# A change to a kernel

A Trainium2 kernel in raw Bass. Each change is traced through the code before it is run; then its result is given, and at the end why.

## The inputs

The reference program's inputs, by name, type and shape:

~~~text
x: float32 [1250, 768]
src: int32 [41250]
dst: int32 [41250]
L0_gnn_Wsrc: float32 [2, 768, 768]
L0_gnn_bsrc: float32 [2, 768]
L0_gnn_Wdst: float32 [2, 768, 768]
L0_gnn_bdst: float32 [2, 768]
L0_gnn_attn: float32 [2, 8, 96]
L0_gnn_ln_w: float32 [2, 768]
L0_gnn_ln_b: float32 [2, 768]
L0_gnn_on_w: float32 [768]
L0_gnn_on_b: float32 [768]
L0_mix_W_qkv: float32 [768, 2304]
L0_mix_b_qkv: float32 [2304]
L0_mix_W_out: float32 [768, 768]
L0_mix_b_out: float32 [768]
L0_ffn_in_weight: float32 [384, 768]
L0_ffn_in_bias: float32 [384]
L0_ffn_out_weight: float32 [384, 768]
~~~

## The kernel

This version passes the check below. Parts that the changes do not touch are left out, as marked.

~~~python
from contextlib import ExitStack, contextmanager
import concourse.bass as bass
from concourse import mybir
F32, BF16, I32 = mybir.dt.float32, mybir.dt.bfloat16, mybir.dt.int32
ALU, ACT, AX = mybir.AluOpType, mybir.ActivationFunctionType, mybir.AxisListType
P = 128
N, D, E = 1250, 768, 41250
LAYERS, H = 2, 8
HD = D // H
NT = -(-N // P)
FULL = N // P
LAST = N - FULL * P
KC = D // P
HALF = D // 2
HK = P // H
# ... lines 16 to 18 left out
TX = H * HX
HM = 4
HH = H // HM
G = 4
ME = G * P
TILE_BITS = 7
UNROLL = 4
S = 32
QS = P // S
# ... lines 28 to 30 left out
NM = -(-TILES // G)
# ... lines 32 to 35 left out
SP_ROWS = SPLIT * S
# ... lines 37 to 75 left out
def rows_of(ap, t):
    return ap[:, bass.ds(t, 1), :].rearrange("p o d -> p (o d)")
def over(ap, n):
    return ap.unsqueeze(1).broadcast_to([ap.shape[0], n, ap.shape[1]])
ROOT_SEED, ROOT_STEPS = float(0x5f3759df), 3
class Norm:
# ... lines 82 to 94 left out
    def vector(self, dve, data, gain=None, offset=None):
# ... lines 96 to 102 left out
    def scales(self, step):
# ... lines 104 to 108 left out
        step(dve.tensor_tensor(self.dev[:], means, self.mean[:].unsqueeze(2).broadcast_to([P, n, 4]), ALU.subtract))
# ... lines 110 to 120 left out
    def apply(self, dve, data, gain, offset):
        if gain is None:
            with dve.Fori(0, NT) as t:
                dve.tensor_scalar(rows_of(data, t), rows_of(data, t), self.mean[:, bass.ds(t, 1)], self.rstd[:, bass.ds(t, 1)],
                                  ALU.subtract, ALU.mult).then_inc(self.applied, 1)
            dve.wait_ge(self.applied, NT)
        else:
            with dve.Fori(0, NT) as t:
                dve.scalar_tensor_tensor(rows_of(data, t), rows_of(data, t), self.mean[:, bass.ds(t, 1)], gain[:],
                                         ALU.subtract, ALU.mult).then_inc(self.applied, 1)
            with dve.Fori(0, NT) as t:
                dve.wait_ge(self.applied, t + 1)
                dve.scalar_tensor_tensor(rows_of(data, t), rows_of(data, t), self.rstd[:, bass.ds(t, 1)], offset[:],
                                         ALU.mult, ALU.add).then_inc(self.applied, 1)
            dve.wait_ge(self.applied, 2 * NT)
def sort_edges(src, dst, nc, iota_p, src_pad, dst_pad, unsorted, src_raw, dst_raw, **_):
    C = RAW // ME
    with nc.If(nc.values_load(unsorted[0:1, 0:1], min_val=0, max_val=E) > 0):
        with ExitStack() as ctx:
# ... lines 140 to 155 left out
            with nc.Block() as block:
                @block.sync
                def _(sp):
# ... lines 159 to 165 left out
                    with sp.Fori(0, C) as c:
                        sp.wait_ge(row_free, c + 1)
                        sp.dma_start(row_i[:], destinations[bass.ds(c, 1), :].broadcast_to([P, ME])).then_inc(row_loaded, 16)
                    with sp.Fori(0, C) as c:
                        sp.wait_ge(row_free, c + (C + 1))
                        sp.dma_start(row_i[:], destinations[bass.ds(c, 1), :].broadcast_to([P, ME])).then_inc(row_loaded, 16)
                        sp.wait_ge(place_seen, c + 1)
                        for raw, to in zip((src_raw, dst_raw), ends):
                            sp.dma_start(to[:], raw[bass.ds(c * ME, ME)].rearrange("(j p) -> p j", p=P),
                                         allow_slow_non_contiguous=True).then_inc(ends_loaded, 16)
                @block.gpsimd
                def _(pool):
# ... lines 178 to 180 left out
                    with pool.Fori(0, C) as c:
# ... lines 182 to 184 left out
                        for pad, what in zip((src_pad, dst_pad), ends):
                            for j in range(G):
                                pool.indirect_dma_start(pad.rearrange("(e o) -> e o", o=1), bass.IndirectOffsetOnAxis(place[:, j:j + 1], 0),
# ... lines 188 to 246 left out
def persistent(nc, sb):
    def dram(name, shape, dtype=F32):
        return nc.dram_tensor(name, shape, dtype).ap()
    return dict(
# ... lines 251 to 257 left out
        head_mask=sb("head_mask", [P, H]),
# ... lines 259 to 261 left out
        src_index=sb("src_index", [P, NM + UNROLL, G], I32),
# ... lines 263 to 271 left out
        dst_pad=dram("dst_pad", [E + ME], I32),
        local_rows=dram("local_rows", [NM, G, P], BF16),
        run_flags=dram("run_flags", [NM, G, 2 * P], BF16),
        global_rows=dram("global_rows", [2 + SLOTS * P]),
        block_list=dram("block_list", [SLOTS], I32),
        table=dram("table", [NT * P, TX]),
        x_mix=dram("x_mix", [P, NT * D]),
    )
def by_head(ap):
    return ap.rearrange("p (g h r) -> p h g r", h=H, r=QUAD)
BANKS = 4
SCANS = 4
ADDS = 2 * G
EXPS = 1 + G
TAIL = 3
JOINED, ALONE = ((0, 1), (2, 3)), (4, 5)
LOOPS = (NM - TAIL) // UNROLL
assert LOOPS * UNROLL + TAIL == NM
def landed(layer, b, rounds):
    return 16 * G * (layer * len(range(b, NM, UNROLL)) + rounds)
def places_of(nc, engine, places, m, macros, count=NS):
    return nc.values_load_multi_w_load_instructions(places[0:1, bass.ds(m * G, macros * G)], engines=(engine,), min_val=0, max_val=count - 1,
                                                    skip_runtime_bounds_check_because="a count of the blocks before the last one, or a spare one")[1]
def macro(i, k):
    return i * UNROLL + k, k % UNROLL, i + k // UNROLL
AT_SIGNALS = ("cleared", "index_ready", "index_seen", "place_ready", "turned_done", "bent", "heads_done", "scanned", "raised", "dropped",
              "turned_back", "weights_ready", "lined_ready", "spread_ready", "totalled", "added", "firsts", "merge_ready", "merged",
              "merge_seen", "joined")
def attend_signals(nc):
    return [nc.alloc_semaphore("at_" + s) for s in (*AT_SIGNALS, *(f"{s}{b}" for s in ("local_loaded", "flags_loaded", "gathered") for b in range(UNROLL)))]
class Ahead:
    def __init__(self, nc, sb):
        self.room = sb("ah_room", [P, 2 * G * TX])
        self.w_src, self.w_loaded = self.room[:, 0:KC * D].rearrange("p (c n) -> p c n", c=KC), nc.alloc_semaphore("ah_w_loaded")
        self.rows = [self.room[:, b * G * TX:(b + 1) * G * TX].rearrange("p (j x) -> p j x", j=G) for b in range(2)]
        self.place = [sb(f"ah_place{b}", [SP_ROWS, ME], BF16) for b in range(2)]
        self.index = [sb(f"ah_index{b}", [P, G], I32) for b in range(UNROLL)]
        self.attn_rows, self.attn_size, self.attn_sign = sb("ah_attn_rows", [KC, P]), sb("ah_attn_size", [P, KC]), sb("ah_attn_sign", [P, KC])
        self.cont_b, self.ends = sb("ah_cont_b", [P, 1], BF16), sb("ah_ends", [P, 2])
        self.pair_sign, self.sign_mask = sb("ah_pair_sign", [P, KC]), sb("ah_sign_mask", [P, KC, H])
def attend(layer, ahead, sums, table, local_rows, run_flags, src_index, dst_local, first_dst, still_first, block_of, sum_of,
           iota_row, split_of, ident, head_rows, quarter_mask, dst_rows, sems, nc, **_):
    with ExitStack() as ctx:
        def sb(name, shape, dtype=F32):
            return ctx.enter_context(nc.sbuf_tensor(f"{name}_{layer}", shape, dtype))
        def psum(name):
            return ctx.enter_context(nc.psum_tensor(f"{name}_{layer}", [P, BANK], F32))
        rows = [*ahead.rows, *(sb(f"at_rows{b}", [P, G, TX])[:] for b in range(2, UNROLL))]
        index, attn_size, pair_sign, sign_mask = ahead.index, ahead.attn_size, ahead.pair_sign, ahead.sign_mask
        place = [*ahead.place, *(sb(f"at_place{b}", [SP_ROWS, ME], BF16) for b in range(2, UNROLL))]
        relu = [sb(f"at_relu{c}", [P, ME]) for c in range(KC)]
        flags = [sb(f"at_flags{b}", [P, 2, P], BF16) for b in range(UNROLL)]
        left = [sb(f"at_left{b}", [P, P]) for b in range(2)]
        right, shifted = sb("at_right", [P, P]), sb("at_shifted", [P, P])
        rise, drop, first_max = sb("at_rise", [P, 1]), sb("at_drop", [P, G * HH]), sb("at_first_max", [P, 1])
        weight = sb("at_weight", [P, G * H])
        factor = [sb(f"at_factor{b}", [P, G, HH]) for b in range(2)]
        lined = sb("at_lined", [P, G, S])
        spread = sb("at_spread", [P, G, H, S])
        reached, known, apart = sb("at_reached", [P, 1]), sb("at_known", [P, 1]), sb("at_apart", [P, 1])
        cont, single, cont_b, ends = sb("at_cont", [P, 1]), sb("at_single", [P, 1]), ahead.cont_b, ahead.ends
        gap, merge = sb("at_gap", [P, 2, G * HH]), sb("at_merge", [P, G, 2, HH])
        scaled = [[spread[:].rearrange("p j h d -> p (j h d)")[:, (j * HH + k) * HW:(j * HH + k + 1) * HW] for k in range(HH)] for j in range(G - 1)]
        turned = [psum(f"at_turned{c}") for c in range(BANKS)]
        heads = psum("at_heads")
        back = psum("at_back")
        total = [psum(f"at_total{b}") for b in range(2)]
        (cleared, index_ready, index_seen, place_ready, turned_done, bent, heads_done, scanned, raised, dropped, turned_back, weights_ready,
         lined_ready, spread_ready, totalled, added, firsts, merge_ready, merged, merge_seen, joined) = sems[0:len(AT_SIGNALS)]
        local_loaded, flags_loaded, gathered = (
            sems[len(AT_SIGNALS) + k * UNROLL:len(AT_SIGNALS) + (k + 1) * UNROLL] for k in range(3))
        def chunk(b, c):
            return (b * KC + c) % BANKS
        def head_row(j):
            return heads[j * S:j * S + H, 0:P]
        def part(j):
            return total[j // 2][:, j % 2 * HH * HX:(j % 2 + 1) * HH * HX].rearrange("p (k d) -> p k d", k=HH)
        with nc.Block() as block:
            @block.sync
            def _(sp):
# ... lines 352 to 359 stand in the diff
                    sp.wait_ge(scanned, m * SCANS + (SCANS + 2))
                    load_flags(m + UNROLL, b)
                for b in range(UNROLL):
                    load_flags(b, b)
                    if b > 1:
                        load_local(b, b)
                with sp.Fori(0, LOOPS - 1) as i:
                    for b in range(UNROLL):
                        reload(i * UNROLL + b, b)
                for m in range((LOOPS - 1) * UNROLL, NM - UNROLL):
                    reload(m, m % UNROLL)
            @block.gpsimd
            def _(pool):
                def gather(m, b, paced=True):
                    pool.wait_ge(index_ready, m + 1)
                    for j in range(G):
                        if paced and j == 2:
                            pool.wait_ge(scanned, (m - 3) * SCANS + 2 * SCANS)
                        if paced and j == 3:
                            pool.wait_ge(spread_ready, m - 2)
                        pool.sem_inc(index_seen, 1)
                        pool.indirect_dma_start(rows[b][:, j, :], None, table,
                                                bass.IndirectOffsetOnAxis(index[b][:, j:j + 1], 0)).then_inc(gathered[b], 16)
                for b in range(2, UNROLL):
                    gather(b, b, paced=False)
                with pool.Fori(1, LOOPS) as i:
                    for b in range(UNROLL):
                        gather(i * UNROLL + b, b)
                for m in range(LOOPS * UNROLL, NM):
                    gather(m, m % UNROLL)
                for b in range(UNROLL):
                    pool.wait_ge(gathered[b], landed(layer, b, len(range(b, NM, UNROLL))))
            @block.scalar
            def _(act):
                def bend(m, b, c, first=False):
                    if not first:
                        act.wait_ge(heads_done, m)
                    act.wait_ge(turned_done, m * KC + (c + 1))
                    act.activation(relu[c][:], turned[chunk(b, c)][:], ACT.Relu, scale=attn_size[:, c:c + 1]).then_inc(bent, 1)
                def drops(m, b):
                    act.wait_ge(scanned, m * SCANS + (SCANS + 2))
                    act.activation(rise[:], left[(b + 1) % 2][:, P - 1:P], ACT.Identity, bias=right[:, 0:1], scale=-1.0).then_inc(raised, 1)
                    act.wait_ge(raised, m + 2)
                    act.activation(drop[:], quarter_mask[:, 0], ACT.Relu, scale=rise[:]).then_inc(dropped, 1)
                def weights(m):
                    act.wait_ge(turned_back, 2 * m + 1)
                    act.activation(weight[:].rearrange("p (j h) -> p j h", j=G), back[:, 0:P].rearrange("p (j r) -> p j r", j=G)[:, :, 0:H],
                                   ACT.Exp).then_inc(weights_ready, 1)
                def factors(m, b):
                    act.wait_ge(turned_back, 2 * m + 2)
                    for j in range(G):
                        act.activation(factor[b % 2][:, j, :], heads[:, P + j * HH:P + (j + 1) * HH], ACT.Exp,
                                       scale=first_dst[:, bass.ds(m * G + j, 1)]).then_inc(weights_ready, 1)
                def slot(turn, head, first=False, fresh=False):
                    if turn:
                        bend(turn[0], turn[1], 0, first)
                        bend(turn[0], turn[1], 1, first)
                    if head:
                        drops(head[0], head[1])
                        weights(head[0])
                    if turn:
                        bend(turn[0], turn[1], 2, first)
                        bend(turn[0], turn[1], 3, first)
                        bend(turn[0], turn[1], 4, first)
                    if head:
                        factors(head[0], head[1])
                    if turn:
                        bend(turn[0], turn[1], 5, first)
                act.sem_inc(bent, BANKS)
                slot(macro(0, 0), None, first=True)
                slot(macro(0, 1), macro(0, 0))
                with act.Fori(0, LOOPS) as i:
                    for b in range(UNROLL):
                        slot(macro(i, b + 2), macro(i, b + 1))
                slot(macro(LOOPS, 2), macro(LOOPS, 1))
                slot(None, macro(LOOPS, 2))
                act.wait_ge(merged, 1)
                for j in range(1, G):
                    act.activation(merge[:, j], back[:, 0:2 * G * HH].rearrange("p (s j k) -> p j s k", s=2, j=G)[:, j], ACT.Exp,
                                   scale=first_dst[:, j:j + 1]).then_inc(merge_seen, 1)
            @block.tensor
            def _(pe):
                def turn_chunk(m, b, round, at, c):
                    if c == 0:
                        pe.wait_ge(gathered[b], landed(layer, b, round + 1))
                        pe.wait_ge(place_ready, m + 1)
                    pe.wait_ge(bent, m * KC + (c + 1))
                    for j in range(G):
                        into = turned[chunk(b, c)][:, j * P:(j + 1) * P]
                        pe.matmul(into, dst_rows[:, bass.ds(at[j], 1), c * P:(c + 1) * P].rearrange("p o d -> p (o d)"),
                                  place[b][:, j * P:(j + 1) * P], start=True, stop=False)
                        last = pe.matmul(into, rows[b][:, j, c * P:(c + 1) * P], ident[:],
                                         is_transpose=True, start=False, stop=True)
                    last.then_inc(turned_done, 1)
                def sum_heads(m, b):
                    pe.wait_ge(scanned, m * SCANS + SCANS)
                    pe.wait_ge(weights_ready, m * EXPS + EXPS)
                    for j in range(G):
                        pe.matmul(head_row(j), rows[b][:, j, D + 1::QUAD], ident[:], start=True, stop=False)
                    for c in ALONE:
                        pe.wait_ge(bent, m * KC + (BANKS + c + 1))
                        for j in range(G):
                            pe.matmul(head_row(j), sign_mask[:, c, :], relu[c][:, j * P:(j + 1) * P], start=False, stop=False)
                    for k, (_, c) in enumerate(JOINED):
                        pe.wait_ge(joined, m * len(JOINED) + (k + 1))
                        for j in range(G):
                            last = pe.matmul(head_row(j), sign_mask[:, c, :], relu[c][:, j * P:(j + 1) * P], start=False, stop=c == JOINED[-1][1])
                    last.then_inc(heads_done, 1)
                def turn_back(m):
                    pe.wait_ge(weights_ready, m * EXPS + EXPS)
                    pe.wait_ge(scanned, m * SCANS + (SCANS + 3))
                    pe.transpose(back[:, 0:P], shifted[:], ident[:]).then_inc(turned_back, 1)
                def sum_drops(m):
                    pe.wait_ge(dropped, m + 1)
                    pe.matmul(heads[:, P:P + G * HH], head_rows[:], drop[:], start=True, stop=True).then_inc(turned_back, 1)
                def messages(m, b, pair):
                    if pair == 0:
                        pe.wait_ge(spread_ready, m + 1)
                    pe.wait_ge(added, m * ADDS + (pair + 1) * ADDS // 2)
                    for j in (2 * pair, 2 * pair + 1):
                        for h in range(H):
                            last = pe.matmul(part(j)[h % HM * S:(h % HM + 1) * S, h // HM, :], spread[:, j, h, :],
                                             rows[b][:, j, :].rearrange("p (g h r) -> p h g r", h=H, r=QUAD)[:, h], start=True, stop=True)
                    last.then_inc(totalled, 1)
                def slot(turn, head, message):
                    if turn:
                        at = places_of(nc, mybir.EngineType.PE, block_of, turn[0], 1)
                    if message:
                        for pair in range(2):
                            messages(message[0], message[1], pair)
                    if head:
                        sum_heads(head[0], head[1])
                    if turn:
                        for c in range(3):
                            turn_chunk(*turn, at, c)
                    if head:
                        turn_back(head[0])
                    if turn:
                        for c in range(3, 5):
                            turn_chunk(*turn, at, c)
                    if head:
                        sum_drops(head[0])
                    if turn:
                        turn_chunk(*turn, at, 5)
                pe.sem_inc(weights_ready, EXPS)
                pe.sem_inc(added, ADDS)
                slot(macro(0, 0), None, None)
                slot(macro(0, 1), macro(0, 0), None)
                for i in range(LOOPS):
                    for b in range(UNROLL):
                        slot(macro(i, b + 2), macro(i, b + 1), macro(i, b))
                slot(macro(LOOPS, 2), macro(LOOPS, 1), macro(LOOPS, 0))
                slot(None, macro(LOOPS, 2), macro(LOOPS, 1))
                slot(None, None, macro(LOOPS, 2))
                pe.wait_ge(merge_ready, 1)
                pe.matmul(back[:, 0:2 * G * HH], head_rows[:], gap[:].rearrange("p s k -> p (s k)"), start=True, stop=True).then_inc(merged, 1)
            @block.vector
            def _(dve):
                def build_place(m, b, round):
                    dve.wait_ge(local_loaded[b], 16 * (round + 1))
                    dve.tensor_scalar(place[b][:], place[b][:], split_of[0:SP_ROWS], None, ALU.is_equal).then_inc(place_ready, 1)
                def line_up(m, fresh):
                    if not fresh:
                        dve.wait_ge(spread_ready, m)
                    dve.tensor_tensor(lined[:], over(iota_row[:, 0:S], G),
                                      rows_of(dst_local, m).unsqueeze(2).broadcast_to([P, G, S]), ALU.is_equal).then_inc(lined_ready, 1)
                def join(m):
                    for from_, c in JOINED:
                        dve.wait_ge(bent, m * KC + (BANKS + c + 1))
                        dve.scalar_tensor_tensor(relu[c][:], relu[from_][:], pair_sign[:, c:c + 1], relu[c][:], ALU.mult, ALU.add).then_inc(joined, 1)
# ... lines 530 to 536 stand in the diff
                    dve.wait_ge(scanned, m * SCANS + (SCANS + 1))
                    dve.tensor_tensor_scan(right[:, ::-1], flags[b][:, 1, ::-1], left[b % 2][:, ::-1], -FAR, ALU.add, ALU.max).then_inc(scanned, 1)
                def shift(m):
                    dve.wait_ge(scanned, m * SCANS + (SCANS + 2))
                    dve.tensor_tensor(shifted[:], heads[:, 0:P], right[:], ALU.subtract).then_inc(scanned, 1)
                def first_maximum(m):
                    dve.scalar_tensor_tensor(first_max[:], right[:, 0:1], still_first[:, bass.ds(m, 1)], first_max[:], ALU.add, ALU.max).then_inc(scanned, 1)
                def spread_out(m, b):
                    dve.wait_ge(lined_ready, m + 1)
                    dve.wait_ge(weights_ready, m * EXPS + (EXPS + 1))
                    dve.tensor_tensor(spread[:], lined[:].unsqueeze(2).broadcast_to([P, G, H, S]),
                                      weight[:].rearrange("p (j h) -> p j h", j=G).unsqueeze(3).broadcast_to([P, G, H, S]), ALU.mult).then_inc(spread_ready, 1)
                def add_total(m, b, j, at):
                    dve.wait_ge(totalled, m * 2 + (j // 2 + 1))
                    if j == 0:
                        dve.wait_ge(weights_ready, m * EXPS + 2 * EXPS)
                        dve.wait_ge(added, m * ADDS + ADDS)
                    into = sums[:, bass.ds(at[j], 1), :].rearrange("p o (k d) -> p (o k) d", k=HH)
                    for k in range(HH):
                        dve.scalar_tensor_tensor(into[:, k], into[:, k], factor[b % 2][:, j, k:k + 1], part(j)[:, k, 0:HW],
                                                 ALU.mult, ALU.add).then_inc(added, 1)
                def copy_index(m, b):
                    dve.tensor_copy(index[b][:], rows_of(src_index, m)).then_inc(index_ready, 1)
                def slot(head, message, after=None, fresh=False, more=False):
                    if message:
                        at = places_of(nc, mybir.EngineType.DVE, sum_of, message[0], 1, NS + G - 1)
                    if head:
                        line_up(head[0], fresh)
                        join(head[0])
                    if message:
                        for j in range(G):
                            add_total(message[0], message[1], j, at)
                    if more:
                        copy_index(message[0] + UNROLL, message[1])
                    if head:
                        scan_left(*head)
                        scan_right(head[0], head[1])
                        shift(head[0])
                        first_maximum(head[0])
                    if after:
                        build_place(*after)
                    if head:
                        spread_out(head[0], head[1])
                dve.memset(heads[:, 0:P], 0.0).then_inc(cleared, 1)
                dve.memset(left[1][:], -FAR).then_inc(cleared, 1)
                dve.memset(first_max[:], -FAR).then_inc(cleared, 1)
                dve.wait_ge(cleared, 3)
                dve.sem_inc(scanned, SCANS)
                dve.sem_inc(raised, 1)
                step = Link(dve, firsts)
                step(dve.memset(known[:], 0.0))
                step(dve.tensor_copy(cont[:], cont_b[:]))
                step(dve.tensor_tensor(single[:], ends[:, 0:1], ends[:, 1:2], ALU.not_equal))
                step(dve.tensor_scalar(single[:], single[:], -FAR, None, ALU.mult))
                slot(None, None, macro(0, 2))
                slot(macro(0, 0), None, None, fresh=True)
                with dve.Fori(0, LOOPS) as i:
                    for b in range(UNROLL):
                        slot(macro(i, b + 1), macro(i, b), macro(i, b + 3), more=True)
                slot(macro(LOOPS, 1), macro(LOOPS, 0))
                slot(macro(LOOPS, 2), macro(LOOPS, 1))
                dve.wait_ge(scanned, NM * SCANS + SCANS)
                carry = left[(NM - 1) % 2]
                for j in range(1, G):
                    here, there = slice((j - 1) * S, j * S), slice(j * S, (j + 1) * S)
                    if j == 1:
                        step(dve.tensor_copy(reached[there], carry[here, P - 1:P]))
                    else:
                        step(dve.scalar_tensor_tensor(apart[here], known[here], single[here], carry[here, P - 1:P], ALU.add, ALU.max))
                        step(dve.tensor_copy(reached[there], apart[here]))
                    step(dve.tensor_tensor(known[there], reached[there], cont[there], ALU.add))
                step(dve.tensor_tensor(apart[:], known[:], first_max[:], ALU.subtract))
                step(dve.tensor_scalar(gap[:].rearrange("p s k -> p (s k)"), quarter_mask[:].rearrange("p s k -> p (s k)"), apart[:], 0.0, ALU.mult, ALU.max))
                dve.sem_inc(merge_ready, 1)
                slot(None, macro(LOOPS, 2))
                at = places_of(nc, mybir.EngineType.DVE, block_of, 0, 1)
                dve.wait_ge(merge_seen, G - 1)
                dve.wait_ge(added, NM * ADDS + ADDS)
                for j in range(1, G):
                    spare = sums[:, NS + j - 1, :].rearrange("p (k d) -> p k d", k=HH)
                    for k in range(HH):
                        dve.tensor_scalar(scaled[j - 1][k], spare[:, k], merge[:, j, 0, k:k + 1], None, ALU.mult).then_inc(firsts, 1)
                step.at += HH * (G - 1)
                for j in range(1, G):
                    into = sums[:, bass.ds(at[j], 1), :].rearrange("p o (k d) -> p (o k) d", k=HH)
                    dve.wait_ge(firsts, step.at)
                    for k in range(HH):
                        dve.scalar_tensor_tensor(into[:, k], into[:, k], merge[:, j, 1, k:k + 1], scaled[j - 1][k], ALU.mult, ALU.add).then_inc(firsts, 1)
                    step.at += HH
                dve.wait_ge(firsts, step.at)
PARTS = ((0, 3), (3, 3), (6, 4))
W_KV = 2 * D
CUT = -(-NT * P // 3)
CUTS = [(at, min(CUT, NT * P - at)) for at in range(0, NT * P, CUT)]
assert CUT <= BANK
def load_and_mix(keep, x, src, dst, W_qkv, b_qkv, nodes_t, kv, wq, q_bias, wq_loaded, q_bias_loaded, nc, nodes, ident, iota_p, node_of, iota_row,
                 row_valid, head_mask, head_rows, quarter_mask, src_pad, dst_pad, unsorted, **_):
    with ExitStack() as ctx:
        sb = allocator(nc, ctx)
        w = [sb(f"mx_w{s}", [P, KC, D]) for s in range(2)]
        kv_bias = sb("mx_kv_bias", [P, W_KV])
        key, key_low, key_phi = sb("mx_key", [P, D]), sb("mx_key_low", [P, D]), [sb(f"mx_key_phi{b}", [P, D]) for b in range(2)]
        value = [sb(f"mx_value{b}", [P, PAIRS, P + 1]) for b in range(2)]
        head_of = sb("mx_head_of", [P, HM])
        zeros = sb("mx_zeros", [1, ME], I32)
        here_i, next_i = sb("mx_here_i", [EP, ER], I32), sb("mx_next_i", [EP, ER], I32)
        here, after, falls = sb("mx_here", [EP, ER]), sb("mx_after", [EP, ER]), sb("mx_falls", [EP, ER])
        count, ones = sb("mx_count", [EP, 1]), sb("mx_ones", [EP, P])
        shift = sb("mx_shift", [P, NT])
        turned = ctx.enter_context(nc.psum_tensor("mx_turned", [P, 2 * BANK], F32))
        key_ps = ctx.enter_context(nc.psum_tensor("mx_key_ps", [P, 2, BANK], F32))
        value_ps = ctx.enter_context(nc.psum_tensor("mx_value_ps", [P, 2, BANK], F32))
        kv_ps = ctx.enter_context(nc.psum_tensor("mx_kv_ps", [P, 2, BANK], F32))
        falls_ps = kv_ps[:, 0, BANK - 1:BANK]
        (kv_bias_loaded, made, pad_zero, zeros_made, masked, pairs_loaded, padded, counted, summed, checked, stats_done, scaled, node_ready,
         turned_done, turned_copied, key_done, key_taken, low_ready, exp_done, value_done, value_taken, kv_in, kv_done, kv_taken, order,
         cleared) = keep(["mx_" + s for s in (
             "kv_bias_loaded", "made", "pad_zero", "zeros_made", "masked", "pairs_loaded", "padded", "counted", "summed", "checked", "stats_done",
             "scaled", "node_ready", "turned_done", "turned_copied", "key_done", "key_taken", "low_ready", "exp_done", "value_done",
             "value_taken", "kv_in", "kv_done", "kv_taken", "order", "cleared")])
        x_loaded = keep([f"mx_x_loaded{g}" for g in range(len(PARTS))])
        w_loaded = keep([f"mx_w_loaded{s}" for s in range(2)])
        norms = [Norm(sb, f"mx_norm{g}", (stats_done, order, None), n) for g, (_, n) in enumerate(PARTS)]
        with nc.Block() as block:
            @block.sync
            def _(sp):
                def load_x(g):
                    first, last = PARTS[g][0], min(sum(PARTS[g]), FULL)
                    sp.dma_start(nodes[:, first:last, :], x[first * P:last * P, :].rearrange("(t p) d -> p t d", p=P)).then_inc(x_loaded[g], 16)
                def load_w(s):
# ... lines 667 to 670 left out
                sp.dma_start(kv_bias[:], b_qkv[D:].rearrange("(o n) -> o n", o=1).broadcast_to([P, W_KV])).then_inc(kv_bias_loaded, 16)
# ... lines 672 to 679 left out
            def _(pool):
# ... lines 681 to 689 left out
                for q in range(QS):
                    pool.wait_ge(made, 5 + q)
                    pool.iota(node_of[q * S:(q + 1) * S], [[0, 1]], base=0, channel_multiplier=1,
# ... lines 693 to 697 left out
            def _(act):
# ... lines 699 to 712 left out
                act.dma_start(next_i[0:EP - 1, :], bass.AP(dst.tensor, 1, [[ER, EP - 1], [1, ER]])).then_inc(pairs_loaded, 16)
                act.dma_start(next_i[EP - 1:EP, 0:ER - 1], bass.AP(dst.tensor, E - ER + 1, [[ER, 1], [1, ER - 1]])).then_inc(pairs_loaded, 16)
# ... lines 715 to 772 left out
            def _(dve):
# ... lines 774 to 792 left out
                def make_masks():
# ... lines 794 to 800 left out
                    dve.tensor_copy(head_rows[:].rearrange("p (m d) -> p m d", m=HM), head_of[:].unsqueeze(2).broadcast_to([P, HM, S])).then_inc(masked, 1)
# ... lines 802 to 833 left out
                for b in range(2):
                    dve.memset(value[b][:, :, P:], 1.0).then_inc(cleared, 1)
                dve.memset(kv[:], 0.0).then_inc(cleared, 1)
                dve.wait_ge(cleared, 3)
# ... lines 838 to 851 left out
def mix_queries_out_and_index(keep, ahead, Wsrc, W_qkv, nodes_t, kv, wq, q_bias, wq_loaded, q_bias_loaded, out_loads, x, dst, w_out, out_bias, offset, out_loaded, mixed_t, x_mix, nc, ident, iota_p, node_of, split_of, iota_row, src_index,
                      dst_local, first_dst, still_first, block_of, sum_of, src_pad, dst_pad, local_rows, global_rows, run_flags, block_list, **_):
    with ExitStack() as ctx:
# ... lines 855 to 860 left out
        before = sb("ix_before", [1, 1])
# ... lines 862 to 894 left out
        gathered = nc.alloc_semaphore("ix_gathered")
        with nc.Block() as block:
            @block.sync
            def _(sp):
# ... lines 899 to 917 left out
                sp.dma_start(around[:], bass.AP(global_rows.tensor, 0, [[P, P], [P * P, COLS], [1, P + 2]])).then_inc(around_loaded, 16)
# ... lines 919 to 924 left out
                for j, m, c, at, n in stretches():
                    sp.dma_start(run_flags[m:m + n, j, :], runs[at:at + n, c].rearrange("p k e -> p (k e)")).then_inc(listed, 16)
                sp.wait_ge(listed, 2 * 16 * len(stretches()))
            @block.gpsimd
            def _(pool):
                pool.memset(before[:], -2.0).then_inc(before_made, 1)
                pool.wait_ge(base_made, 1)
                for c in range(COLS):
                    for k, pad in enumerate((src_pad, dst_pad)):
                        pool.indirect_dma_start(rows_i[:, c, k, :], None, pad.rearrange("(e o) -> e o", o=1),
                                                bass.IndirectOffsetOnAxis(base_i[:, c:c + 1], 0)).then_inc(gathered, 16)
# ... lines 936 to 957 left out
            def _(pe):
# ... lines 959 to 1005 left out
                def send_firsts():
                    pe.wait_ge(cols_ready, 4)
                    for j in range(G):
                        pe.matmul(ps[j * S:(j + 1) * S, 1, 0:NM], ones[0:1, 0:S], near[:, :, j], start=True, stop=True).then_inc(summed, 1)
# ... lines 1010 to 1015 left out
            def _(dve):
# ... lines 1017 to 1052 left out
                def count_blocks(blocks):
                    for b in blocks:
                        step(dve.tensor_scalar(junk[:], dst_f[:], float((b + 1) * S), None, ALU.is_lt, ALU.add,
                                               accum_out=count[:, b:b + 1]))
                def list_tiles():
# ... lines 1058 to 1065 left out
                    step(dve.tensor_tensor(passed[:], over(first[:, 1:NS], COLS), tile_no[:].unsqueeze(2).broadcast_to([P, COLS, NS - 1]), ALU.is_le))
# ... lines 1067 to 1084 left out
                def bound_tiles():
# ... lines 1086 to 1090 left out
                    step(dve.tensor_scalar(shift[:], blk[:], float(-S), 1.0, ALU.mult, ALU.add))
                    step(dve.tensor_tensor(mask[:], over(iota_row[:, 0:P], COLS), valid[:].unsqueeze(2).broadcast_to([P, COLS, P]), ALU.is_lt))
                def list_rows():
# ... lines 1094 to 1099 left out
                    step(dve.tensor_tensor(local[:], rows[:, :, 1, :], shift[:].unsqueeze(2).broadcast_to([P, COLS, P]), ALU.add))
# ... lines 1101 to 1117 left out
                def compare_firsts():
                    step(dve.tensor_copy(diff[:], dst_local[0:1]))
                    step(dve.tensor_tensor(near[:], diff[:], diff[:, 0:1, :].broadcast_to([1, NM, G]), ALU.is_equal))
                    dve.wait_ge(blocks_loaded, 16)
                    step(dve.tensor_copy(row[:].rearrange("p m j -> p (m j)"), block_of[:]))
                    step(dve.tensor_tensor(same[:], row[:], row[:, 0:1, :].broadcast_to([1, NM, G]), ALU.is_equal))
# ... lines 1124 to 1127 left out
                    step(dve.tensor_tensor(diff[:], spare[:].unsqueeze(1).broadcast_to([1, NM, G]), row[:], ALU.subtract))
# ... lines 1129 to 1140 left out
                for a in range(0, P, MIX_D):
                    own = slice(a, a + MIX_D)
                    dve.tensor_copy(pair_kv[own, :, a:a + MIX_D], kv[own, :, a:a + MIX_D]).then_inc(pair_ready, 1)
                    dve.tensor_copy(pair_sum[own, :, a:a + MIX_D], kv[own, :, P:P + 1].broadcast_to([MIX_D, PAIRS, MIX_D])).then_inc(pair_ready, 1)
# ... lines 1145 to 1182 left out
def mix(keep, ahead, sums, Wsrc, x, src, dst, W_qkv, b_qkv, W_out, b_out, on_b, k):
    nc = k["nc"]
    with ExitStack() as ctx:
# ... lines 1186 to 1194 left out
        out_loads = (
            (w_out[:], W_out.rearrange("(c p) n -> p c n", p=P), out_loaded),
            (out_bias[:], b_out.rearrange("(o n) -> o n", o=1).broadcast_to([P, D]), out_loaded),
            (offset[:], on_b.rearrange("(o n) -> o n", o=1).broadcast_to([P, D]), out_loaded))
# ... lines 1199 to 1234 left out
class Settle:
    def __init__(self, nc, sb, psum, name, layer, sums, nodes, ident, ln_w, ln_b, norms, spare_ps=None, spared=0):
# ... lines 1237 to 1243 left out
        self.inverse = sb(name + "_inverse", [P, H])
# ... lines 1245 to 1250 left out
    def load(self, sp):
        sp.dma_start(self.gain[:], self.ln_w[self.layer:self.layer + 1, :].broadcast_to([P, D])).then_inc(self.loaded, 16)
        sp.dma_start(self.offset[:], self.ln_b[self.layer:self.layer + 1, :].broadcast_to([P, D])).then_inc(self.loaded, 16)
    def move(self, pe, t):
        if t >= (2 if self.spare_ps is not None and t < self.spared else 1):
            pe.wait_ge(self.averaged, t - 1 if self.spare_ps is not None and t < self.spared else t)
        for k in range(HH):
            for m in range(HM):
                for q in range(QS):
                    last = pe.matmul(self.target(t)[q * S:(q + 1) * S, k, m * HW:(m + 1) * HW], self.ident[:, m * S:(m + 1) * S],
# ... lines 1261 to 1264 left out
    def take(self, step, t):
# ... lines 1266 to 1275 left out
        dve.tensor_tensor(self.heads(self.mean[t % 2][:]), self.target(t)[:, :, 0:HM * HW].rearrange("p k (m d) -> p k m d", m=HM)[:, :, :, 0:HD],
                          inverse.unsqueeze(3).broadcast_to([P, HH, HM, HD]), ALU.mult).then_inc(self.averaged, 1)
# ... lines 1278 to 1313 left out
def heads_half(ap, half):
    return ap.rearrange("p (g x) -> p g x", x=H * QUAD)[:, :, half * H * QUAD // 2:(half + 1) * H * QUAD // 2]
def turnover(layer, ahead, Wsrc, bsrc, Wdst, bdst, attn, ln_w, ln_b, sums, dst_rows, worn, index_ready, place_ready, local_loaded, gathered, nc, ident, split_of, local_rows, nodes, table, head_mask,
             src_index, run_flags, global_rows, **_):
    with ExitStack() as ctx:
# ... lines 1319 to 1348 left out
        with nc.Block() as block:
            @block.gpsimd
            def _(pool):
# ... lines 1352 to 1365 left out
                for j in range(G):
                    quarter, first, last = slice(j * S, (j + 1) * S), 1 + j * NM * P, (j + 1) * NM * P
                    pool.dma_start(ahead.cont_b[quarter], run_flags[0:1, j, 0:1].broadcast_to([S, 1])).then_inc(ends_loaded, 16)
                    for k, at in enumerate((first, last)):
                        pool.dma_start(ahead.ends[quarter, k:k + 1], global_rows[at:at + 1].rearrange("(o e) -> o e", o=1).broadcast_to([S, 1])).then_inc(ends_loaded, 16)
# ... lines 1371 to 1379 left out
                pool.wait_ge(index_ready, UNROLL)
                for b in range(2):
                    for j in range(G):
                        pool.sem_inc(rest_cleared, 1)
                        pool.indirect_dma_start(ahead.rows[b][:, j, :], None, table,
                                                bass.IndirectOffsetOnAxis(ahead.index[b][:, j:j + 1], 0)).then_inc(gathered[b], 16)
# ... lines 1386 to 1393 left out
            def _(sp):
# ... lines 1395 to 1403 left out
                sp.dma_start(prod[:], attn.rearrange("l h d -> l (h d)")[layer:layer + 1, :].broadcast_to([P, D])).then_inc(attn_loaded, 16)
                for s, b in enumerate((bsrc, bdst)):
                    sp.dma_start(bias[s][:], b[layer:layer + 1, :].broadcast_to([P, D])).then_inc(bias_loaded, 16)
# ... lines 1407 to 1418 left out
                for b in range(2):
                    sp.dma_start(ahead.place[b][:], local_rows[b:b + 1].rearrange("o j e -> o (j e)").broadcast_to([SP_ROWS, ME])).then_inc(local_loaded[b], 16)
                for t in range(NT):
                    sp.wait_ge(split_done, 2 * (SPLIT * t + SPLIT))
                    for q in range(QS if t + 1 < NT else QS // 2):
                        sp.dma_start(dst_rows[:, t + q * NT, :], parts[t % 2][q * S:(q + 1) * S, :, :]).then_inc(parts_moved[t % 2], 16)
# ... lines 1425 to 1429 left out
            def _(act):
# ... lines 1431 to 1442 left out
                def scale_attn():
                    act.wait_ge(attn_loaded, 16)
                    act.activation(by_head(attn_lin[:]), prod[:].rearrange("p (h g r) -> p h g r", h=H, r=QUAD), ACT.Copy, scale=SLOPE).then_inc(attn_ready, 1)
# ... lines 1446 to 1470 left out
                for q in range(QS // 2, QS):
                    act.dma_start(dst_rows[:, NT - 1 + q * NT, :], parts[(NT - 1) % 2][q * S:(q + 1) * S, :, :]).then_inc(parts_moved[(NT - 1) % 2], 16)
# ... lines 1473 to 1530 left out
            def _(dve):
                step, settling = Link(dve, order), Link(dve, settle.order) if settle else None
                def add_bias(i, row, offset, ready=()):
                    for half in range(2):
                        heads = slice(half * H // 2, (half + 1) * H // 2)
                        dve.wait_ge(product_done, 2 * i + half + 1)
                        step(dve.tensor_tensor(by_head(row[:, 0:D])[:, heads], ps[i % 2][:, half, 0:HALF].rearrange("p (h g r) -> p h g r", h=H // 2, r=QUAD),
                                               offset[:, half * HALF:(half + 1) * HALF].rearrange("p (h g r) -> p h g r", h=H // 2, r=QUAD), ALU.add))
# ... lines 1539 to 1605 left out
                for b in range(UNROLL):
# ... lines 1607 to 1617 left out
def finish(on_w, in_weight, in_bias, out_weight, out, ln_w, ln_b, sums, nc, ident, nodes, x_mix, **_):
    with ExitStack() as ctx:
# ... lines 1620 to 1646 left out
        with nc.Block() as block:
# ... lines 1648 to 1662 left out
            def _(sp):
# ... lines 1664 to 1667 left out
                sp.dma_start(gain[:], on_w.rearrange("(o n) -> o n", o=1).broadcast_to([P, D])).then_inc(gain_loaded, 16)
# ... lines 1669 to 1863 left out
def program(nc, x, src, dst, Wsrc, bsrc, Wdst, bdst, attn, ln_w, ln_b, on_w, on_b, W_qkv, b_qkv, W_out, b_out,
            in_weight, in_bias, out_weight, out):
    with ExitStack() as ctx:
# ... lines 1867 to 1869 left out
        with ExitStack() as inner, ExitStack() as held:
# ... lines 1871 to 1873 left out
            for layer in range(LAYERS):
                turnover(layer, ahead, Wsrc, bsrc, Wdst, bdst, attn, ln_w, ln_b, sums, dst_rows, worn=sems[0:-UNROLL] if layer else worn,
                         index_ready=sems[AT_SIGNALS.index("index_ready")], place_ready=sems[AT_SIGNALS.index("place_ready")],
                         local_loaded=sems[len(AT_SIGNALS):len(AT_SIGNALS) + 2], gathered=sems[-UNROLL:], **k)
# ... lines 1878 to 1900 left out
~~~

## The check

Each version is built for the chip and then run in the instruction-level simulator with its race detector on. The run must end, and the outputs must be finite and agree with the reference within bounds. A version can fail by a data race, a semaphore race, a deadlock, NaN or inf, wrong values, a read of memory that it has not written, or a refusal by the build. The simulator fills memory that was never written with NaN and refuses most reads of bytes that still belong to an earlier tile.

## Change 1, to the kernel above

~~~diff
--- before.py
+++ after.py
@@ -352,8 +352,9 @@
                 def load_local(m, b):
                     sp.dma_start(place[b][:], local_rows[bass.ds(m, 1)].rearrange("o j e -> o (j e)").broadcast_to([SP_ROWS, ME])).then_inc(local_loaded[b], 16)
                 def load_flags(m, b):
-                    sp.dma_start(flags[b][:].rearrange("p k e -> p (k e)"),
-                                 run_flags[bass.ds(m, 1)].rearrange("o j f -> (o j) f").unsqueeze(1).broadcast_to([G, S, 2 * P])).then_inc(flags_loaded[b], 16)
+                    for j in range(G):
+                        sp.dma_start(flags[b][j * S:j * S + H].rearrange("p k e -> p (k e)"),
+                                     run_flags[bass.ds(m, 1), j].broadcast_to([H, 2 * P])).then_inc(flags_loaded[b], 16)
                 def reload(m, b):
                     sp.wait_ge(turned_done, m * KC + KC)
                     load_local(m + UNROLL, b)
@@ -530,7 +531,7 @@
                 def scan_left(m, b, round):
                     dve.wait_ge(heads_done, m + 1)
                     dve.wait_ge(raised, m + 1)
-                    dve.wait_ge(flags_loaded[b], 16 * (round + 1))
+                    dve.wait_ge(flags_loaded[b], 16 * G * (round + 1))
                     dve.tensor_tensor_scan(left[b % 2][:], flags[b][:, 0, :], heads[:, 0:P], left[(b + 1) % 2][:, P - 1:P],
                                            ALU.add, ALU.max).then_inc(scanned, 1)
                 def scan_right(m, b):
~~~

### Trace

1. Hunk one: `load_flags` becomes four DMAs per macro, one for each `j`. Each fills `flags[b][j * S:j * S + H]` from `run_flags[bass.ds(m, 1), j]`, broadcast to `[H, 2 * P]`, and each adds 16 to `flags_loaded[b]`. Hunk two: `scan_left` waits for `16 * G * (round + 1)` instead of `16 * (round + 1)`.

2. Shapes. `run_flags` is `[NM, G, 2 * P]`, so the indexed source is `[1, 256]`, broadcast to `[8, 256]`. The destination `flags[b][j*32:j*32+8]` is `[8, 2, 128]`, rearranged to `[8, 256]`. Both sides are BF16, so no cast is asked of the sync queue. Row content is unchanged: partition `j*32 + h` gets row `j`, as in the old `[G, S, 2 * P]` broadcast. This closes.

3. Semaphore count. Round 0 of buffer 0 posts 4 x 16 = 64, and the wait is 16*4*1 = 64. Round 1 (m = 4) waits for 128, and round 2 for 192. Could one of several DMAs in flight fill the count for another? All four of a round must reach their full 16 to make 64 more, since the next round's loads are not yet issued. `reload(m, b)` first waits `scanned >= m * SCANS + 6`. With the initial `sem_inc(scanned, SCANS)`, macro m's scans bring `scanned` to 4m+5 and 4m+6, so the reload follows `scan_right` of m. The Trainium skill's DMA page says only the full increment means the data landed, and here the full sum is waited for. The last rounds follow the same formula. `flags_loaded` lies in `sems[0:-UNROLL]`, the list handed to `turnover` as `worn` for later layers; its handling is left out, but the old absolute wait depended on the same reset.

4. Write-after-read on `flags[b]`. The readers are `scan_left` (row 0 half) and `scan_right` (row 1 half), both finished at `scanned` 4m+6 before the reload. No unordered access appears.

5. Which partitions do the readers touch? Now written: 0-7, 32-39, 64-71, 96-103, that is 32 of 128. `scan_left` runs on `flags[b][:, 0, :]` and `scan_right` on `flags[b][:, 1, ::-1]`, all 128 partitions. Does another line fill partitions 8-31, 40-63, 72-95, 104-127? The vector prologue memsets `heads[:, 0:P]`, `left[1]` and `first_max` only. `flags` is allocated inside `attend`, not in `Ahead`, so no earlier phase writes it under that name. Those 96 partitions are never written for this tensor.

6. What do they contain? If the address was untouched, NaN. If an earlier phase used it, residue read as BF16; low halves of fp32 words can form NaN or infinity patterns. `heads` is zero in the unused rows, by the memset. On partition 8, `left` becomes max(NaN + state, 0) at every step, and `right` is then max(flag + state, left). An ALU max that drops NaN would mask this.

7. Do the extra rows stay harmless downstream? `shifted` is transposed through PE, and `weights` reads only `[:, :, 0:H]`, so a pass-through transpose confines that path. The other path does not: `rise` is an Identity of `left[...][:, P-1:P]` and `right[:, 0:1]` over all 128 partitions. `drop` is `Relu(quarter_mask * rise)` over all partitions, and even a zero mask entry times NaN is NaN.

8. `sum_drops` issues `pe.matmul(heads[:, P:P + G * HH], head_rows[:], drop[:])`, contracting over all 128 partitions. A NaN in `drop` at partition 8 reaches every output partition, because zero times NaN remains NaN. `factors` takes Exp of that into `factor`, and `add_total` multiplies `sums` by it. The definitions that fill `quarter_mask` are left out, but zero rows there do not remove NaN.

9. A second route: `first_maximum` takes `right[:, 0:1]` on every partition, `apart` subtracts it, and `gap` feeds another 128-partition contraction into `back`. The `max` with 0.0 could hide NaN there, but step 8 has already reached `sums` in layer 0.

10. Weighing: shapes, counts and buffer reuse hold, so race and deadlock are unlikely. The reads of 96 unwritten partitions occur on every schedule from macro 0. The natural sign is non-finite data entering the scans and spreading through the `head_rows` contraction. Finite residue or a NaN-dropping max is the only escape. The forecast is NaN or inf.

Verdict before the run: it produces NaN or inf (chance of passing: 7 in 100).

### Result

The version read memory that it had not written, or went out of bounds.

~~~text
RuntimeError: Attempt to read data for sbuf tensor at_flags0_0 (id: 158) accessed memory that's potentially conflicting with
  - pr0_dst_row (line 60, 
~~~

## Trying a fix

Step 5 found this: `at_flags0_0` is buffer 0, layer 0; its unwritten partitions still belong to `pr0_dst_row`, and the message is cut after line 60. This repair fills `flags` before the narrowed loads, which then have to wait for that fill.

~~~diff
--- before.py
+++ after.py
@@ -361,4 +361,5 @@
                     sp.wait_ge(scanned, m * SCANS + (SCANS + 2))
                     load_flags(m + UNROLL, b)
+                sp.wait_ge(cleared, UNROLL + 3)
                 for b in range(UNROLL):
                     load_flags(b, b)
@@ -582,5 +583,7 @@
                 dve.memset(left[1][:], -FAR).then_inc(cleared, 1)
                 dve.memset(first_max[:], -FAR).then_inc(cleared, 1)
-                dve.wait_ge(cleared, 3)
+                for b in range(UNROLL):
+                    dve.memset(flags[b][:], 0.0).then_inc(cleared, 1)
+                dve.wait_ge(cleared, UNROLL + 3)
                 dve.sem_inc(scanned, SCANS)
                 dve.sem_inc(raised, 1)
~~~

Four memsets write every partition; `cleared` reaches 7 before either the sync queue loads or the scans read. Unused rows of `heads` are zero, so zero flags give `left`, `right` and `rise` of zero. No memset waits on a load, so no cycle arises, and no space is added. The remaining risk is the left-out reset of `cleared` between layers, which likely already serves the old wait, and some fault hidden behind the first. Chance of passing: 90 in 100.

The patched version passed the check.

The run confirms that filling `flags` first and holding the narrowed loads behind it cures the refused read; the patched version was not run on a chip. The wait for 7 also holds the first `load_local` calls, an overlap given up. The forecast's "`rise` of zero" fails at macro 0: `left[1]` holds `-FAR`, so `rise` is `FAR` in idle rows. That `cleared` is reset in left-out lines was a guess.

## Why change 1 failed

For most reads, a tensor's bytes have to be written before the reader's access pattern covers them, even in rows whose results are dropped; the stated check counts a read of unwritten memory as a failure, and the simulator refuses most reads while the bytes belong to an earlier tensor. The old `broadcast_to([G, S, 2 * P])` protected the scans, since 4 × 32 rows fill all 128 partitions.

A chip has no such check and would scan leftover bytes. Whether outputs suffer depends on the residue and on partly left-out definitions.

The trace in hindsight. The forecast missed the way of failing, though the trace reached the true cause. Step 5 decided it. Step 10 is false in "Finite residue or a NaN-dropping max is the only escape" and in forecasting "NaN or inf": the read itself is refused while the bytes belong to an earlier tensor, whatever they hold, so the propagation in steps 6 to 9 is never reached. Step 6 named the case of an address that "an earlier phase used" but followed its values rather than the check's refusal. Steps 7 and 8 lean on `quarter_mask`, whose filling is left out. The counts in step 3, 64 and 128, and `scanned` at 4m+6, hold. Two details are wrong without effect on the forecast: `reload` waits on `turned_done` before it waits on `scanned` (step 3), and the vector prologue also memsets `known` (step 5), which is not `flags`. The pass of the patched version leaves open whether NaN would have spread.

To carry over. When a load is narrowed to the rows that matter, compare the partitions that it and any other write still fill with those every reader's access pattern covers. Where the simulator refuses reads of an earlier tensor's bytes, test that refusal before following the values.
